# A change to a kernel

A Trainium2 kernel in raw Bass. Each change is traced through the code before it is run; then its result is given, and at the end why.

## The inputs

From the reference program:

~~~python
kernel_name = 'mk_cond_seq_d4_seqx_r2_28f49e'
~~~

The reference program's inputs, by name, type and shape:

~~~text
x: float32 [8, 512, 512]
cond_2048: float32 [8, 1024]
cond_1024: float32 [8, 512]
mask_BxS_ik0: int32 [8, 512]
mask_BxSx1_fk1: float32 [8, 512, 1]
mask_BxS_ff1: float32 [8, 512]
L0_cond_norm_scale: float32 [512]
L0_cond_norm_bias: float32 [512]
L0_cond_Wq: float32 [512, 512]
L0_cond_bq: float32 [512]
L0_cond_Wk: float32 [512, 512]
L0_cond_bk: float32 [512]
L0_cond_Wv: float32 [512, 512]
L0_cond_bv: float32 [512]
L0_cond_film_emb_W: float32 [1024, 1024]
L0_cond_film_emb_b: float32 [1024]
L0_cond_film_norm_scale: float32 [512]
L0_cond_film_norm_bias: float32 [512]
L0_cond_film_out_W: float32 [512, 512]
L0_cond_film_out_b: float32 [512]
L1_cond_ln_w: float32 [512]
L1_cond_ln_b: float32 [512]
L1_cond_Wq: float32 [512, 512]
L1_cond_bq: float32 [512]
L1_cond_Wk: float32 [512, 512]
L1_cond_bk: float32 [512]
L1_cond_Wv: float32 [512, 512]
L1_cond_bv: float32 [512]
L1_cond_W_emb: float32 [1024, 1024]
L1_cond_b_emb: float32 [1024]
L1_cond_ln2_w: float32 [512]
L1_cond_ln2_b: float32 [512]
L1_cond_W_out: float32 [512, 512]
L1_cond_b_out: float32 [512]
L2_cond_norm_w: float32 [512]
L2_cond_norm_b: float32 [512]
L2_cond_q_w: float32 [512, 512]
L2_cond_q_b: float32 [512]
L2_cond_k_w: float32 [512, 512]
L2_cond_k_b: float32 [512]
L2_cond_v_w: float32 [512, 512]
L2_cond_v_b: float32 [512]
L2_cond_emb_w: float32 [1024, 1024]
L2_cond_emb_b: float32 [1024]
L2_cond_sb_norm_w: float32 [512]
L2_cond_sb_norm_b: float32 [512]
L2_cond_out_w: float32 [512, 512]
L2_cond_out_b: float32 [512]
L3_cond_norm1_g: float32 [512]
L3_cond_norm1_b: float32 [512]
L3_cond_norm2_g: float32 [512]
L3_cond_norm2_b: float32 [512]
L3_cond_Wx: float32 [1024, 512]
L3_cond_bx: float32 [1024]
L3_cond_Wz: float32 [1024, 512]
L3_cond_bz: float32 [1024]
L3_cond_Wf: float32 [512, 1024]
L3_cond_bf: float32 [512]
L3_cond_Wada: float32 [1536, 1024]
L3_cond_bada: float32 [1536]
L3_cond_Wc1: float32 [1024, 1024]
L3_cond_bc1: float32 [1024]
L3_cond_Wc2: float32 [1024, 1024]
L3_cond_bc2: float32 [1024]
L3_cond_Wdbc1: float32 [96, 1024]
L3_cond_Wdt1: float32 [1024, 64]
L3_cond_bdt1: float32 [1024]
L3_cond_Alog1: float32 [1024, 16]
L3_cond_Dp1: float32 [1024]
L3_cond_Wdbc2: float32 [96, 1024]
L3_cond_Wdt2: float32 [1024, 64]
L3_cond_bdt2: float32 [1024]
L3_cond_Alog2: float32 [1024, 16]
L3_cond_Dp2: float32 [1024]
~~~

## The kernel

This version passes the check below. Parts that the changes do not touch are left out, as marked.

~~~python
import concourse.bass as bass
from concourse import mybir
from contextlib import ExitStack
F32 = mybir.dt.float32
I32 = mybir.dt.int32
ALU = mybir.AluOpType
ACT = mybir.ActivationFunctionType
AX = mybir.AxisListType
P = 128
B = 8
T = 512
D = 512
# ... lines 13 to 15 left out
TT = T // P
DT = D // P
ET = E // P
EPS = 1e-5
NEG = -1.0e30
SP_CAP = 40.0
NW, NB, BQ, BK, FS, FH, N2W, N2B = range(8)
# ... lines 23 to 26 left out
        for name, n, engine in plan:
            self.first[name] = len(self.by)
            self.by += [engine] * n
        for engine in set(self.by):
            self.per[engine] = self.by.count(engine)
        self.n = len(self.by)
    def full(self, b, name, k=0):
        return (b + 1) * self.n + self.first[name] + k + 1
    def drained(self, b, name, k=0):
        at = self.first[name] + k
        engine = self.by[at]
        return engine, (b + 1) * self.per[engine] + self.by[: at + 1].count(engine)
    def before(self, b, name, k, ring):
        at = self.first[name] + k - ring
# ... lines 41 to 43 left out
        engine = self.by[at + self.n]
        return engine, b * self.per[engine] + self.by[: at + self.n + 1].count(engine)
def absent(stages, eng, semaphore, by, b, first, n=1):
    plan = stages.plan
    at = [i[0] for i in plan].index(first)
    count = lambda part: sum(k for _, k, engine in part if by in ("pe", engine))
    if not count(plan[at:at + n]):
        return
    before = (b + 1) * count(plan) + count(plan[:at])
# ... lines 53 to 55 left out
class LayerSemaphores:
    def __init__(self, nc):
        self.nc, self.held = nc, []
    def take(self, name):
        self.held.append(self.nc.alloc_semaphore(name=name))
        return self.held[-1]
# ... lines 62 to 67 left out
        sb = lambda n, s, t=F32: ctx.enter_context(nc.sbuf_tensor("pro_" + n, s, t))
        sem = lambda n: sems.take("pro_" + n)
        cond = sb("cond", [B, E])
        ident = sb("ident", [P, P])
        silu_t = sb("silu_t", [P, ET, B])
        w_mod = [sb(f"w_mod{i}", [P, ET, 512]) for i in range(2)]
        cols = sb("cols", [P, 3, 8 * DT])
# ... lines 75 to 79 left out
        rows = [sb(f"rows{i}", [B, 512]) for i in range(2)]
# ... lines 81 to 90 left out
        full, drained, mod_step, ada_ready = sem("full"), sem("drained"), sem("mod_step"), sem("ada_ready")
# ... lines 92 to 131 left out
            def _(act):
                act.wait_ge(loaded, 96)
                act.activation(cond[:, :], cond[:, :], ACT.Silu).then_inc(silu_ready, 1)
                for i in range(2 * ET):
                    act.wait_ge(tile_full, i + 1)
                    if i >= 2:
                        act.wait_ge(stored[i % 2], 16 * (i // 2))
                    act.activation(wz_tile[i % 2][:, :], banks[6 + i % 2][:, :], ACT.Copy).then_inc(tile_ready, 1)
# ... lines 140 to 163 left out
                def turn(i):
                    pe.wait_ge(fused_ready, i + 1)
                    if i >= 2:
                        pe.wait_ge(tile_ready, i - 1)
                    for k in range(DT):
                        last = pe.transpose(banks[6 + i % 2][:, k * P:(k + 1) * P],
                                            wz_all[i // ET][:, i % ET, k * P:(k + 1) * P], ident[:, :])
                    last.then_inc(tile_full, 1)
# ... lines 172 to 275 left out
def attention_layer(nc, sems, d, mod_all, banks, layer, x_in, x_out):
    H = (16, 8, 16)[layer]
    dh = D // H
# ... lines 279 to 289 left out
        return banks[(4 if name in ("V", "YT", "K", "Q") else 0) + k]
    pre = f"l{layer}_"
    HG = 4
    NG = H // HG
    UNITS = TT * H
    with ExitStack() as ctx:
        sb = lambda n, s, t=F32: ctx.enter_context(nc.sbuf_tensor(pre + n, s, t))
        sem = lambda n: sems.take(pre + n)
        w = [sb(f"w{i}", [P, DT, D]) for i in range(4)]
        cols = sb("cols", [P, 8 * DT])
        rows = sb("rows", [P, 3, D])
        ident = sb("ident", [P, P])
        block_mask = sb("block_mask", [P, P])
        minus_half = sb("minus_half", [P, TT])
        keep_in = sb("keep_in", [P, B * TT], I32 if layer == 0 else F32)
        keep = sb("keep", [P, B * TT])
        mask_in = [sb(f"mask_in{j}", [P, T], I32 if layer == 0 else F32) for j in range(2)]
        mask_add = sb("mask_add", [P, T])
        x = [sb(f"x{j}", [P, TT, D]) for j in range(2)]
        out = [sb(f"out{j}", [P, TT, D]) for j in range(2)]
        xn = sb("xn", [P, TT, D])
        xn_t = sb("xn_t", [P, DT, T])
        k_t = sb("k_t", [P, DT, T])
        v_tm = sb("v_tm", [P, TT, D])
        q_t = sb("q_t", [P, DT, T])
        stats = sb("stats", [P, TT, 6])
        mv = sb("mv", [P, TT, 2])
        rstd = sb("rstd", [P, TT])
        y_stats = sb("y_stats", [P, TT, 6])
        y_mv = sb("y_mv", [P, TT, 2])
        y_rstd = sb("y_rstd", [P, TT])
# ... lines 321 to 323 left out
        q_sum = sb("q_sum", [P, TT, H])
        if linear:
            k_tm, q_tm, y = (sb(n, [P, TT, D]) for n in ("k_tm", "q_tm", "y"))
            h_t = sb("h_t", [P, DT, T])
            attn = sb("attn", [P, DT, P])
        else:
            prob = sb("prob", [P, 2 * HG, T])
            prob_t = sb("prob_t", [P, 2, HG, TT, T])
            y_t = sb("y_t", [P, DT, T])
            y, h_t = prob[:, 0:TT, :], prob[:, TT:2 * TT, :]
            s_max = sb("s_max", [P, TT * H])
        const_loaded, const_ready, passed = sem("const_loaded"), sem("const_ready"), sem("passed")
        half_ready = sem("half_ready")
        w_ready = [sem(f"w_ready{i}") for i in range(4)]
        x_loaded = [sem(f"x_loaded{j}") for j in range(2)]
        mask_loaded = [sem(f"mask_loaded{j}") for j in range(2)]
        x_stored = [sem(f"x_stored{j}") for j in range(2)]
        psum_full = sem("psum_full")
        drained = {"act": sem("act_drained"), "dve": sem("dve_drained")}
        mask_ready, stats_ready, mv_ready = sem("mask_ready"), sem("stats_ready"), sem("mv_ready")
        var_ready, rstd_ready, xn_ready, xb_ready = sem("var_ready"), sem("rstd_ready"), sem("xn_ready"), sem("xb_ready")
# ... lines 345 to 347 left out
        q_sum_ready, v_ready, out_ready = sem("q_sum_ready"), sem("v_ready"), sem("out_ready")
        y_stats_ready, y_mv_ready, y_var_ready = sem("y_stats_ready"), sem("y_mv_ready"), sem("y_var_ready")
        y_rstd_ready, yn_ready = sem("y_rstd_ready"), sem("yn_ready")
        s_full, s_drained, p_ready = sem("s_full"), sem("s_drained"), sem("p_ready")
        pt_full, pt_ready, pv_done, y_drained = sem("pt_full"), sem("pt_ready"), sem("pv_done"), sem("y_drained")
# ... lines 353 to 366 left out
        def wait_drained(b, name, k):
            engine, count = st.drained(b, name, k)
            return drained[engine], count
# ... lines 370 to 393 left out
            def scores(g):
                quad, t = g // TT, g % TT
                for i in range(HG):
                    if g > 0:
                        pe.wait_ge(s_drained, b * UNITS + g * HG + i - HG + 1)
                    head = slice(dh * i, dh * (i + 1))
                    pe.matmul(banks[i][:, :], q_t[head, quad, t * P:(t + 1) * P], k_t[head, quad, :],
                              start=True, stop=True).then_inc(s_full, 1)
# ... lines 402 to 409 left out
            def values(quad):
                pe.wait_ge(pt_ready, b * UNITS + (quad + 1) * TT * HG)
                if quad >= 2:
                    pe.wait_ge(y_drained, b * DT + quad - 1)
                for m in range(TT):
                    for i in range(HG):
                        h = quad * HG + i
                        last = pe.matmul(banks[6 + quad % 2][dh * i:dh * (i + 1), :], v_tm[:, m, h * dh:(h + 1) * dh],
                                         prob_t[:, quad % 2, i, m, :], start=(m == 0), stop=(m == TT - 1))
                last.then_inc(pv_done, 1)
# ... lines 420 to 433 left out
            def exps(g):
                for i in range(HG):
                    u = g * HG + i
                    act.wait_ge(s_drained, b * UNITS + u + 1)
                    h = (g // TT) * HG + i
                    act.activation(prob[:, u % (2 * HG), :], prob[:, u % (2 * HG), :], ACT.Exp, scale=-1.0,
                                   bias=s_max[:, u:u + 1],
                                   accum_out=q_sum[:, g % TT, h:h + 1]).then_inc(p_ready, 1)
# ... lines 442 to 444 left out
            def scores(g):
                for i in range(HG):
                    u = g * HG + i
                    dve.wait_ge(s_full, b * UNITS + u + 1)
                    if u >= 2 * HG:
                        dve.wait_ge(pt_full, b * UNITS + u - 2 * HG + 1)
                    dve.sem_inc(passed, 1)
                    dve.tensor_tensor_reduce(out=prob[:, u % (2 * HG), :], in0=banks[i][:, :],
                                             in1=mask_add[:, :], op0=ALU.add, op1=ALU.min, scale=-1.0,
                                             scalar=3.0e38, accum_out=s_max[:, u:u + 1]).then_inc(s_drained, 1)
            def y_copy(quad):
                dve.wait_ge(pv_done, b * NG + quad + 1)
                dve.tensor_copy(y_t[:, quad, :], banks[6 + quad % 2][:, :]).then_inc(y_drained, 1)
# ... lines 458 to 481 left out
        with nc.Block() as block:
# ... lines 483 to 492 left out
                def load(b, j):
                    sp.dma_start(x[j][:, :, :], x_in[b].rearrange("(t p) n -> p t n", p=P)).then_inc(x_loaded[j], 16)
                    sp.dma_start(mask_in[j][:, :], d[f"mask{layer}"][b].broadcast_to([P, T])).then_inc(mask_loaded[j], 16)
# ... lines 496 to 523 left out
                def norms(b, pair, j):
                    pool.wait_ge(mv_ready, (b + 1) * TT)
                    pool.sem_inc(passed, 1)
                    pool.tensor_scalar(rstd[:, :], mv[:, :, 1], EPS, 0.0, ALU.add, ALU.add).then_inc(var_ready, 1)
                    pool.wait_ge(var_ready, b + 1)
                    pool.tensor_tensor(rstd[:, :], rstd[:, :], minus_half[:, :], ALU.pow).then_inc(rstd_ready, 1)
                    pool.wait_ge(x_stored[j], pair * 16 + 16)
                    pool.sem_inc(passed, 1)
                    pool.wait_ge(xn_ready, (b + 1) * TT)
                    pool.tensor_tensor(out[j][:, :, :], x[j][:, :, :],
                                       rows[:, 2, :].unsqueeze(1).broadcast_to([P, TT, D]), ALU.add
                                       ).then_inc(xb_ready, 1)
# ... lines 536 to 549 left out
                def drain(b, name, k, out, func, **kw):
                    act.wait_ge(psum_full, st.full(b, name, k))
                    act.activation(out, bank_of(name, k)[:, :], func, **kw).then_inc(drained["act"], 1)
# ... lines 553 to 671 left out
            def _(dve):
# ... lines 673 to 679 left out
                col = lambda v, k: cols[:, v * DT + k:v * DT + k + 1]
                def norm_stats(b, src, out, agg, stats_sem, agg_sem):
                    for t in range(TT):
                        dve.bn_stats(out[:, t, :], src[:, t, :]).then_inc(stats_sem, 1)
                    for t in range(TT):
                        dve.wait_ge(stats_sem, b * TT + t + 1)
                        dve.sem_inc(passed, 1)
                        dve.bn_aggr(agg[:, t, :], out[:, t, :]).then_inc(agg_sem, 1)
                def mask(b, pair, j):
                    dve.wait_ge(mask_loaded[j], pair * 16 + 16)
                    if layer == 0:
                        dve.tensor_scalar(mask_add[:, :], mask_in[j][:, :], 1.0, NEG, ALU.is_equal, ALU.mult
                                          ).then_inc(mask_ready, 1)
                    else:
                        dve.tensor_scalar(mask_add[:, :], mask_in[j][:, :], 1.0, 1.0e6, ALU.subtract, ALU.mult
                                          ).then_inc(mask_ready, 1)
                def norms(b, pair, j):
                    if linear:
                        mask(b, pair, j)
                    dve.wait_ge(x_loaded[j], pair * 16 + 16)
                    norm_stats(b, x[j], stats, mv, stats_ready, mv_ready)
                    dve.wait_ge(rstd_ready, b + 1)
                    if not isinstance(b, int) or b > 0:
                        dve.wait_ge(psum_full, st.full(b - 2, "T", DT - 1))
                    for t in range(TT):
                        dve.tensor_scalar(xn[:, t, :], x[j][:, t, :], mv[:, t, 0:1], rstd[:, t:t + 1],
                                          ALU.subtract, ALU.mult).then_inc(xn_ready, 1)
# ... lines 707 to 710 left out
                        dve.scalar_tensor_tensor(k_t[:, k, :], bank_of("K", k)[:, :], col(BK, k), mask_add[:, :],
                                                 ALU.add, ALU.add).then_inc(drained["dve"], 1)
# ... lines 713 to 720 left out
                        dve.tensor_tensor(q_tm[:, t, :], bank_of("Q", t)[:, :], rows[:, 0, :], ALU.add
                                          ).then_inc(drained["dve"], 1)
# ... lines 723 to 728 left out
                def body(b, pair, j, last):
# ... lines 730 to 743 left out
                        dve.tensor_tensor(v_tm[:, t, :], bank_of("V", t)[:, :], rows[:, 1, :], ALU.add
                                          ).then_inc(drained["dve"], 1)
# ... lines 746 to 748 left out
                    if linear:
# ... lines 750 to 754 left out
                        dve.wait_ge(q_sum_ready, 2 * b + 1)
                        dve.reciprocal(q_sum[:, :, :], q_sum[:, :, :]).then_inc(q_sum_ready, 1)
                        for g in range(DT):
                            dve.wait_ge(psum_full, st.full(b, "A", g))
                            if layer == 0:
                                ins = dve.tensor_tensor(attn[:, g, :], bank_of("A", g)[:, 0:P], block_mask[:, :],
                                                        ALU.mult)
                            else:
                                ins = dve.scalar_tensor_tensor(attn[:, g, :], bank_of("A", g)[:, 0:P],
                                                               k_sum[:, g:g + 1], block_mask[:, :], ALU.mult, ALU.mult)
                            ins.then_inc(drained["dve"], 1)
                        dve.wait_ge(q_sum_ready, 2 * b + 2)
                        for t in range(TT):
                            dve.wait_ge(psum_full, st.full(b, "Y", t))
                            dve.tensor_tensor(y[:, t, :].rearrange("p (h e) -> p h e", e=dh),
                                              bank_of("Y", t)[:, :].rearrange("p (h e) -> p h e", e=dh),
                                              q_sum[:, t, :].unsqueeze(2).broadcast_to([P, H, dh]), ALU.mult
                                              ).then_inc(drained["dve"], 1)
                        dve.wait_ge(*wait_drained(b, "Y", TT - 1))
                    else:
                        dve.wait_ge(mask_ready, b + 2)
                        attention_dve(dve, b)
                    norm_stats(b, y, y_stats, y_mv, y_stats_ready, y_mv_ready)
                    dve.wait_ge(y_rstd_ready, b + 1)
                    for t in range(TT):
                        dve.tensor_scalar(y[:, t, :], y[:, t, :], y_mv[:, t, 0:1], y_rstd[:, t:t + 1],
                                          ALU.subtract, ALU.mult).then_inc(yn_ready, 1)
                    if last:
                        absent(st, dve, drained["dve"], "dve", b, "T", 2)
                        absent(st, dve, drained["dve"], "dve", b, "Q", 1)
                    elif linear:
                        next_k(b)
                        next_q(b)
                    dve.wait_ge(xb_ready, b + 1)
                    for t in range(TT):
                        dve.wait_ge(psum_full, st.full(b, "O", t))
                        dve.tensor_tensor(out[j][:, t, :], bank_of("O", t)[:, :], out[j][:, t, :], ALU.add
                                          ).then_inc(drained["dve"], 1)
                    dve.wait_ge(*wait_drained(b, "O", TT - 1))
                    dve.sem_inc(out_ready, TT)
                first = [i[0] for i in plan].index("T")
                absent(st, dve, drained["dve"], "dve", -1, plan[0][0], first)
                norms(0, 0, 0)
                if linear:
                    next_k(-1)
# ... lines 800 to 805 stand in the diff
        sem = lambda n: sems.take("fr_" + n)
        two = range(2)
        ident = sb("ident", [P, P])
        wx = sb("wx", [P, DT, E])
        w_dbc = sb("w_dbc", [P, 2, DT, 96])
        b_bias = sb("b_bias", [P, 2, 96])
        c_bias = sb("c_bias", [R + N, 2])
        bf_row = sb("bf_row", [P, D])
        minus_half = sb("minus_half", [P, TT])
        x = [sb(f"x{j}", [P, TT, D]) for j in two]
        ada = [sb(f"ada{j}", [P, 3, D]) for j in two]
        xs = [sb(f"xs{j}", [P, TT, D]) for j in two]
        xn = [sb(f"xn{j}", [P, TT, D]) for j in two]
        resid = sb("resid", [P, TT, D])
        xn_t = [sb(f"xn_t{j}", [P, DT, T]) for j in two]
        mx = sb("mx", [P, ET, T])
        dbc = [sb(f"dbc{s}", [R + N, T]) for s in two]
        b_tm = sb("b_tm", [P, TT, 2, N])
        stats = sb("stats", [P, TT, 6])
        mv = sb("mv", [P, TT, 2])
        rstd = sb("rstd", [P, TT])
# ... lines 827 to 829 left out
        cols = mod_all["ssm_cols"]
        const_loaded, half_ready = sem("const_loaded"), sem("half_ready")
        x_loaded, ada_loaded = [sem(f"x_loaded{j}") for j in two], [sem(f"ada_loaded{j}") for j in two]
        stats_ready, mv_ready, var_ready, rstd_ready = sem("stats"), sem("mv"), sem("var"), sem("rstd")
        stats2_ready, mv2_ready, var2_ready, rstd2_ready = sem("stats2"), sem("mv2"), sem("var2"), sem("rstd2")
        norm_ready, scale_ready, xs_ready, xn_ready = sem("norm"), sem("scale"), sem("xs"), sem("xn")
# ... lines 836 to 840 left out
        with nc.Block() as block:
            @block.sync
            def _(sp):
                sp.dma_start(ident[:, :], d["ident"]).then_inc(const_loaded, 16)
                sp.dma_start(b_bias[:, :, :].rearrange("p s n -> p (s n)"), d["dbc_bias_d"].broadcast_to([P, 192])
                             ).then_inc(const_loaded, 16)
                for s in range(2):
                    sp.dma_start(c_bias[:, s:s + 1], d["dbc_bias_d"][:, s * 96:s * 96 + R + N].rearrange("o n -> n o")
                                 ).then_inc(const_loaded, 16)
                sp.dma_start(bf_row[:, :], d["bf_row"].broadcast_to([P, D])).then_inc(const_loaded, 16)
                sp.dma_start(w_dbc[:, :, :, :].rearrange("p s k n -> p (s k n)"), d["wdbc_d"]).then_inc(const_loaded, 16)
                def load(b):
                    sp.dma_start(x[b % 2][:, :, :], x_in[b].rearrange("(t p) n -> p t n", p=P)
                                 ).then_inc(x_loaded[b % 2], 16)
                    sp.dma_start(ada[b % 2][:, :, :].rearrange("p r n -> p (r n)"),
                                 d["ada_d"][b:b + 1, :].broadcast_to([P, 3 * D])).then_inc(ada_loaded[b % 2], 16)
# ... lines 857 to 885 left out
            def _(pool):
# ... lines 887 to 894 left out
                def residual(b):
                    rows = lambda row: row.unsqueeze(1).broadcast_to([P, TT, D])
# ... lines 897 to 912 left out
            def _(act):
                act.wait_ge(const_loaded, 7 * 16)
                for b in range(B):
                    for k in range(DT):
                        act.wait_ge(t_full, b * DT + k + 1)
                        if k == 0 and b >= 2:
                            act.wait_ge(xn_stored, (b - 1) * 16)
                        act.activation(xn_t[b % 2][:, k, :], banks[k % 2], ACT.Identity, scale=cols[:, G2 + k:G2 + k + 1],
                                       bias=cols[:, B2 + k:B2 + k + 1]).then_inc(t_drained, 1)
                    for m in range(ET):
                        act.wait_ge(mx_full, b * ET + m + 1)
                        if m == 0 and b >= 1:
                            act.wait_ge(mx_stored, b * 32)
                        act.activation(mx[:, m, :], banks[6 + m % 2], ACT.Silu, bias=cols[:, BX + m:BX + m + 1]
                                       ).then_inc(mx_ready, 1)
            @block.tensor
            def _(pe):
# ... lines 930 to 965 left out
            def _(dve):
# ... lines 967 to 1018 left out
def scan_layer(nc, sems, d, mod_all, wide, x_out):
# ... lines 1020 to 1026 left out
    with ExitStack() as ctx:
        sb = lambda n, s: ctx.enter_context(nc.sbuf_tensor("sc_" + n, s, F32))
        sem = lambda n: sems.take("sc_" + n)
        two = range(2)
        ident = sb("ident", [P, P])
# ... lines 1032 to 1039 left out
        xn_t = sb("xn_t", [P, DT, T])
# ... lines 1041 to 1058 left out
        cols, bzc = mod_all["ssm_cols"], mod_all["bzc"]
# ... lines 1060 to 1062 left out
        const_loaded, const_ready, cap_ready = sem("const_loaded"), sem("const_ready"), sem("cap_ready")
# ... lines 1064 to 1071 left out
        z_full, z_direct, du_ready, turned, du_t_ready = sem("z_full"), sem("z_direct"), sem("du_ready"), sem("turned"), sem("du_t_ready")
# ... lines 1073 to 1075 left out
        o_full, o_drained, out_ready = sem("o_full"), sem("o_drained"), sem("out_ready")
        with nc.Block() as block:
# ... lines 1078 to 1296 left out
            def _(pe):
# ... lines 1298 to 1324 left out
                def turn(slot):
                    pe.wait_ge(du_ready, slot + 1)
                    for k in range(4):
                        last = pe.transpose(s_bank[:, k * P:(k + 1) * P], du[:, k::4], ident[:, :])
                    last.then_inc(turned, 1)
                def inputs(chunk):
# ... lines 1331 to 1338 left out
                    for k in range(4):
                        for i in range(2):
                            rows = slice(i * 64, (i + 1) * 64)
# ... lines 1342 to 1348 left out
                def sums(quad, h):
# ... lines 1350 to 1354 left out
                    for i in range(2):
                        n = 2 * h + i
                        for g in range(2):
                            to = (g + i) % 2
                            ins = pe.matmul(acc[g][to * 64:(to + 1) * 64, :], half[g * 64:(g + 1) * 64, :],
# ... lines 1360 to 1411 left out
            def _(dve):
# ... lines 1413 to 1449 left out
                def scans(chunk):
                    slot, quad = chunk // 8, chunk // 2
                    s = slot // 8 % 2
                    order = slice(None, None, -1 if s else 1)
# ... lines 1454 to 1457 left out
                    for i in range(2):
                        step = chunk * 2 + i
                        dve.wait_ge(decay_ready, step + 1)
                        dve.tensor_tensor_scan(state[quad % STATES][:, step % 4, order], decay[step % DECAYS][:, order],
                                               pair[:, i, order], 0.0, ALU.mult, ALU.add).then_inc(scanned, 1)
# ... lines 1463 to 1480 left out
def program(nc, d, out):
    with ExitStack() as ctx:
        wide = [ctx.enter_context(nc.psum_tensor(f"wide{i}", [P, 1024], F32)) for i in range(4)]
        banks = [wide[i // 2][:, (i % 2) * 512:(i % 2 + 1) * 512] for i in range(8)]
        sb = lambda n, s: ctx.enter_context(nc.sbuf_tensor(n, s, F32))
        mod_all = {"gain": sb("gain", [P, 3, DT, B]), "shift": sb("shift", [P, 3, DT, B]),
                   "ssm_cols": sb("ssm_cols", [P, 72]), "bzc": sb("bzc", [P, 16])}
        d = dict(d)
        for name, shape in (("wz_tiles", [2 * ET, P, D]), ("wdbc_d", [P, 2 * DT * 96]), ("dbc_bias_d", [1, 192]),
                            ("ada_d", [B, 3 * D]), ("x1", [B, T, D]), ("x2", [B, T, D]), ("x3", [B, T, D]),
                            ("resid_d", [B, T, D]), ("xn_d", [B, P, DT * T]), ("mx_d", [B, ET, P, T]),
                            ("dlt_d", [B, 2, R, T]), ("c_d", [B, 2, N, T]), ("b_d", [B, T, 2 * N])):
            d[name] = nc.dram_tensor(name, shape, F32, kind="Internal").ap()
        cols_loaded = ctx.enter_context(nc.semaphore("cols_loaded"))
        with nc.Block() as block:
            @block.sync
            def _(sp):
                sp.dma_start(mod_all["ssm_cols"][:, :], d["ssm_cols"]).then_inc(cols_loaded, 16)
                sp.wait_ge(cols_loaded, 16)
        sems = LayerSemaphores(nc)
        prologue(nc, sems, d, mod_all, banks)
        sems.clear()
        attention_layer(nc, sems, d, mod_all, banks, 0, d["x"], d["x1"])
# ... lines 1504 to 1510 stand in the diff
        scan_layer(nc, sems, d, mod_all, wide, out)
def kernel(**inputs):
    import numpy as np
    import concourse.bacc as bacc
    from concourse.bass_utils import run_bass_kernel_spmd
    v = {k: np.asarray(a) for k, a in inputs.items()}
    col = lambda a: a.reshape(-1, P).T
    layers = [
        dict(n="L0_cond_", nw="norm_scale", nb="norm_bias", wq="Wq", wk="Wk", wv="Wv", wo="film_out_W", bq="bq",
             bk="bk", bv="bv", bo="film_out_b", mw="film_emb_W", mb="film_emb_b", n2w="film_norm_scale",
             n2b="film_norm_bias"),
        dict(n="L1_cond_", nw="ln_w", nb="ln_b", wq="Wq", wk="Wk", wv="Wv", wo="W_out", bq="bq", bk="bk", bv="bv",
             bo="b_out", mw="W_emb", mb="b_emb", n2w="ln2_w", n2b="ln2_b"),
        dict(n="L2_cond_", nw="norm_w", nb="norm_b", wq="q_w", wk="k_w", wv="v_w", wo="out_w", bq="q_b", bk="k_b",
             bv="v_b", bo="out_b", mw="emb_w", mb="emb_b", n2w="sb_norm_w", n2b="sb_norm_b"),
# ... lines 1526 to 1528 left out
    arrays = {
        "x": v["x"],
        "cond": v["cond_2048"],
        "ident": np.eye(P, dtype=np.float32),
        "block_masks": np.stack([np.kron(np.eye(P // w), np.ones((w, w))) for w in (32, 64)], 1).astype(np.float32),
        "att_w": np.stack([np.stack([g(l, k) for k in ("wq", "wk", "wv", "wo")]) for l in layers]),
        "mod_w": np.stack([g(l, "mw") for l in layers]),
        "att_cols": np.stack([np.concatenate([col(a) for a in (g(l, "nw"), g(l, "nb"), g(l, "bq"), g(l, "bk"),
                                                               g(l, "mb")[:D], g(l, "mb")[D:], g(l, "n2w"),
# ... lines 1538 to 1568 left out
~~~

## The check

Each version is built for the chip and then run in the instruction-level simulator with its race detector on. The run must end, and the outputs must be finite and agree with the reference within bounds. A version can fail by a data race, a semaphore race, a deadlock, NaN or inf, wrong values, a read of memory that it has not written, or a refusal by the build. The simulator fills memory that was never written with NaN and refuses most reads of bytes that still belong to an earlier tile. The race detector takes semaphore waits and drains, with what follows from them, as order. Queue order serves between TensorE's matmuls and transposes, except in the row-tile case below; on another engine it does not order a compute instruction's write after an earlier compute instruction's read, whatever the distance. It also counts as data races, when nothing orders them, two engines on one PSUM bank and 32-partition quadrant, reads included; two matmuls from different row tiles of one tiling mode into one bank and quadrant; and two Pool instructions in which different Q7 cores both read or both write the same 16 partitions, the cores being counted from each operand's start partition. A wait on an engine's compute instruction covers its earlier compute instructions. Most reads of SBUF or PSUM bytes last written under another tensor's name are refused, padding included.

## Change 1, to the kernel above

~~~diff
--- before.py
+++ after.py
@@ -800,6 +800,423 @@
                     next_q(-1)
                 absent(st, dve, drained["dve"], "dve", -1, "O", 1)
                 batches(dve, body)
+def softmax_layer(nc, sems, d, mod_all, banks, x_in, x_out):
+    layer, H = 2, 16
+    dh = D // H
+    HG = 4
+    GROUPS = (H // HG) * TT
+    STEPS = B * GROUPS
+    PT_RING = 2
+    ENGINE = {"YT": "dve", "T": "act", "K": "act", "TY": "act", "Q": "act", "O": "dve", "V": "dve"}
+    s_banks, t_banks, v_bank, f_bank = banks[0:4], banks[4:6], banks[6], banks[7]
+    order = [(name, 0, k) for name in ("T", "K", "Q", "V") for k in range(4)]
+    start, slots = len(order), {}
+    for b in range(B):
+        around = [("YT", b - 1), ("T", b + 1), ("K", b + 1), ("TY", b - 1), ("Q", b + 1), ("O", b - 1), ("V", b + 1)]
+        mine = [(name, c, k) for name, c in around for k in range(4)]
+        for i, part in enumerate(mine):
+            if 0 <= part[1] < B:
+                at = i * 2 * GROUPS // len(mine)
+                slots.setdefault((b * GROUPS + at // 2, at % 2), []).append(part)
+                order.append(part)
+    order += [(name, B - 1, k) for name in ("YT", "TY", "O") for k in range(4)]
+    place = {part: i for i, part in enumerate(order)}
+    def full(name, b, k):
+        return place[name, b, k] + 1
+    def drained_count(at):
+        engine = ENGINE[order[at][0]]
+        return engine, sum(ENGINE[p[0]] == engine for p in order[:at + 1])
+    with ExitStack() as ctx:
+        sb = lambda n, s: ctx.enter_context(nc.sbuf_tensor("l2_" + n, s, F32))
+        sem = lambda n: sems.take("l2_" + n)
+        two = range(2)
+        w = [sb(f"w{i}", [P, DT, D]) for i in range(4)]
+        cols = sb("cols", [P, 8 * DT])
+        rows = sb("rows", [P, 2, D])
+        ident = sb("ident", [P, P])
+        minus_half = sb("minus_half", [P, TT])
+        keep = sb("keep", [P, B * TT])
+        mask_in = sb("mask_in", [P, T])
+        mask_add = [sb(f"mask_add{j}", [P, T]) for j in two]
+        x = sb("x", [P, TT, D])
+        out = [sb(f"out{j}", [P, TT, D]) for j in two]
+        xn = sb("xn", [P, TT, D])
+        xn_t = sb("xn_t", [P, DT, T])
+        k_t = [sb(f"k_t{j}", [P, DT, T]) for j in two]
+        q_t = [sb(f"q_t{j}", [P, DT, T]) for j in two]
+        v_tm = [sb(f"v_tm{j}", [P, TT, D]) for j in two]
+        prob = sb("prob", [P, 2 * HG, T])
+        prob_t = sb("prob_t", [P, PT_RING, HG, TT * P])
+        y_t = sb("y_t", [P, DT, T])
+        y = sb("y", [P, TT, D])
+        h_t = sb("h_t", [P, DT, T])
+        s_max = sb("s_max", [P, 2 * HG])
+        q_sum = [sb(f"q_sum{j}", [P, TT, H]) for j in two]
+        stats = sb("stats", [P, TT, 6])
+        mv = sb("mv", [P, TT, 2])
+        rstd = sb("rstd", [P, TT])
+        y_stats = sb("y_stats", [P, TT, 6])
+        y_mv = sb("y_mv", [P, TT, 2])
+        y_rstd = sb("y_rstd", [P, TT])
+        const_loaded, half_ready = sem("const_loaded"), sem("half_ready")
+        w_ready = [sem(f"w_ready{i}") for i in range(4)]
+        x_loaded, mask_loaded = sem("x_loaded"), sem("mask_loaded")
+        x_stored = [sem(f"x_stored{j}") for j in two]
+        f_full, drained = sem("f_full"), {"act": sem("f_act"), "dve": sem("f_dve")}
+        s_full, s_drained, p_ready, pt_full = sem("s_full"), sem("s_drained"), sem("p_ready"), sem("pt_full")
+        pt_ready = [sem("pt_dve"), sem("pt_act")]
+        pv_done, y_drained = sem("pv_done"), sem("y_drained")
+        mask_ready, stats_ready, mv_ready, var_ready = sem("mask_ready"), sem("stats"), sem("mv"), sem("var")
+        rstd_ready, xn_ready, xb_ready, v_ready = sem("rstd"), sem("xn"), sem("xb"), sem("v_ready")
+        y_stats_ready, y_mv_ready, y_var_ready = sem("y_stats"), sem("y_mv"), sem("y_var")
+        y_rstd_ready, yn_ready, q_sum_ready, out_ready = sem("y_rstd"), sem("yn"), sem("q_sum"), sem("out_ready")
+        def wait_drained(eng, name, b, k):
+            engine, count = drained_count(place[name, b, k])
+            eng.wait_ge(drained[engine], count)
+        with nc.Block() as block:
+            @block.sync
+            def _(sp):
+                sp.dma_start(cols[:, :], d["att_cols"][:, layer, :]).then_inc(const_loaded, 16)
+                sp.dma_start(rows[:, :, :].rearrange("p r n -> p (r n)"),
+                             d["att_rows"][layer:layer + 1, D:3 * D].broadcast_to([P, 2 * D])).then_inc(const_loaded, 16)
+                sp.dma_start(ident[:, :], d["ident"]).then_inc(const_loaded, 16)
+                sp.dma_start(keep[:, :], d["mask2_t"]).then_inc(const_loaded, 16)
+                def load(b):
+                    sp.dma_start(x[:, :, :], x_in[b].rearrange("(t p) n -> p t n", p=P)).then_inc(x_loaded, 16)
+                def load_mask(b):
+                    sp.dma_start(mask_in[:, :], d["mask2"][b].broadcast_to([P, T])).then_inc(mask_loaded, 16)
+                load(0)
+                load_mask(0)
+                for i in (1, 0, 2):
+                    sp.dma_start(w[i][:, :, :], d["att_w"][layer, i].rearrange("(k p) n -> p k n", p=P)
+                                 ).then_inc(w_ready[i], 16)
+                sp.wait_ge(xb_ready, 1)
+                load(1)
+                sp.dma_start(w[3][:, :, :], d["att_w"][layer, 3].rearrange("(k p) n -> p k n", p=P)
+                             ).then_inc(w_ready[3], 16)
+                for b in range(B):
+                    if b + 1 < B:
+                        sp.wait_ge(mask_ready, b + 1)
+                        load_mask(b + 1)
+                    if b >= 1:
+                        sp.wait_ge(out_ready, b * TT)
+                        sp.dma_start(x_out[b - 1].rearrange("(t p) n -> p t n", p=P), out[(b - 1) % 2][:, :, :]
+                                     ).then_inc(x_stored[(b - 1) % 2], 16)
+                    if b + 2 < B:
+                        sp.wait_ge(xb_ready, b + 2)
+                        load(b + 2)
+                sp.wait_ge(out_ready, B * TT)
+                sp.dma_start(x_out[B - 1].rearrange("(t p) n -> p t n", p=P), out[(B - 1) % 2][:, :, :]
+                             ).then_inc(x_stored[(B - 1) % 2], 16)
+                for j in range(2):
+                    sp.wait_ge(x_stored[j], B // 2 * 16)
+            @block.gpsimd
+            def _(pool):
+                pool.memset(minus_half[:, :], -0.5).then_inc(half_ready, 1)
+                pool.wait_ge(half_ready, 1)
+                pool.wait_ge(const_loaded, 4 * 16)
+                def norms(b):
+                    pool.wait_ge(mv_ready, (b + 1) * TT)
+                    pool.tensor_scalar(rstd[:, :], mv[:, :, 1], EPS, 0.0, ALU.add, ALU.add).then_inc(var_ready, 1)
+                    pool.wait_ge(var_ready, b + 1)
+                    pool.tensor_tensor(rstd[:, :], rstd[:, :], minus_half[:, :], ALU.pow).then_inc(rstd_ready, 1)
+                    if b >= 2:
+                        pool.wait_ge(x_stored[b % 2], b // 2 * 16)
+                    pool.wait_ge(xn_ready, (b + 1) * TT)
+                    pool.tensor_tensor(out[b % 2][:, :, :], x[:, :, :],
+                                       rows[:, 1, :].unsqueeze(1).broadcast_to([P, TT, D]), ALU.add
+                                       ).then_inc(xb_ready, 1)
+                def y_norms(b):
+                    pool.wait_ge(y_mv_ready, (b + 1) * TT)
+                    pool.tensor_scalar(y_rstd[:, :], y_mv[:, :, 1], EPS, 0.0, ALU.add, ALU.add).then_inc(y_var_ready, 1)
+                    pool.wait_ge(y_var_ready, b + 1)
+                    pool.tensor_tensor(y_rstd[:, :], y_rstd[:, :], minus_half[:, :], ALU.pow).then_inc(y_rstd_ready, 1)
+                norms(0)
+                for b in range(1, B):
+                    if b >= 2:
+                        y_norms(b - 2)
+                    norms(b)
+                y_norms(B - 2)
+                y_norms(B - 1)
+            @block.scalar
+            def _(act):
+                act.wait_ge(const_loaded, 4 * 16)
+                col = lambda v, k: cols[:, v * DT + k:v * DT + k + 1]
+                def drain(name, b, k):
+                    if ENGINE[name] != "act":
+                        return
+                    act.wait_ge(f_full, full(name, b, k))
+                    if name == "T":
+                        ins = act.activation(xn_t[:, k, :], f_bank, ACT.Identity, scale=col(NW, k), bias=col(NB, k))
+                    elif name == "K":
+                        ins = act.activation(k_t[b % 2][:, k, :], f_bank, ACT.Identity, bias=col(BK, k))
+                    elif name == "Q":
+                        ins = act.activation(q_t[b % 2][:, k, :], f_bank, ACT.Identity, bias=col(BQ, k))
+                    else:
+                        ins = act.activation(h_t[:, k, :], f_bank, ACT.Silu, scale=mod_all["gain"][:, layer, k, b:b + 1],
+                                             bias=mod_all["shift"][:, layer, k, b:b + 1])
+                    ins.then_inc(drained["act"], 1)
+                def exps(step, i):
+                    u = step * HG + i
+                    b, g = step // GROUPS, step % GROUPS
+                    h = (g // TT) * HG + i
+                    act.wait_ge(s_drained, u + 1)
+                    act.activation(prob[:, u % (2 * HG), :], prob[:, u % (2 * HG), :], ACT.Exp, scale=-1.0,
+                                   bias=s_max[:, u % (2 * HG):u % (2 * HG) + 1],
+                                   accum_out=q_sum[b % 2][:, g % TT, h:h + 1]).then_inc(p_ready, 1)
+                def turned(step, i):
+                    u = step * HG + i
+                    act.wait_ge(pt_full, u + 1)
+                    if step >= PT_RING:
+                        act.wait_ge(pv_done, step - PT_RING + 1)
+                    act.activation(prob_t[:, step % PT_RING, i, :], t_banks[u % 2], ACT.Copy).then_inc(pt_ready[1], 1)
+                for part in order[:start]:
+                    drain(*part)
+                for i in range(HG):
+                    exps(0, i)
+                for step in range(STEPS):
+                    more = step + 1 < STEPS
+                    if more:
+                        exps(step + 1, 0)
+                        exps(step + 1, 1)
+                    for part in slots.get((step, 0), []):
+                        drain(*part)
+                    turned(step, 2)
+                    if more:
+                        exps(step + 1, 2)
+                    turned(step, 3)
+                    if more:
+                        exps(step + 1, 3)
+                    for part in slots.get((step, 1), []):
+                        drain(*part)
+                for k in range(4):
+                    drain("TY", B - 1, k)
+            @block.tensor
+            def _(pe):
+                pe.wait_ge(const_loaded, 4 * 16)
+                wq, wk, wv, wo = w
+                def filler(name, b, k):
+                    at = place[name, b, k]
+                    if at >= 1:
+                        engine, count = drained_count(at - 1)
+                        pe.wait_ge(drained[engine], count)
+                    if name == "YT":
+                        if k == 0:
+                            pe.wait_ge(y_drained, (b + 1) * DT)
+                        for i in range(4):
+                            last = pe.transpose(f_bank[:, i * P:(i + 1) * P], y_t[:, i, k * P:(k + 1) * P], ident[:, :])
+                    elif name == "T":
+                        if k == 0:
+                            pe.wait_ge(xn_ready, (b + 1) * TT)
+                        for i in range(4):
+                            last = pe.transpose(f_bank[:, i * P:(i + 1) * P], xn[:, i, k * P:(k + 1) * P], ident[:, :])
+                    elif name == "TY":
+                        if k == 0:
+                            pe.wait_ge(yn_ready, (b + 1) * TT)
+                        for i in range(4):
+                            last = pe.transpose(f_bank[:, i * P:(i + 1) * P], y[:, i, k * P:(k + 1) * P], ident[:, :])
+                    elif name in ("K", "Q"):
+                        weight = wk if name == "K" else wq
+                        if b == 0:
+                            pe.wait_ge(w_ready[1 if name == "K" else 0], 16)
+                        for i in range(DT):
+                            last = pe.matmul(f_bank, weight[:, i, k * P:(k + 1) * P], xn_t[:, i, :],
+                                             start=(i == 0), stop=(i == DT - 1))
+                    else:
+                        src, weight = (xn_t, wv) if name == "V" else (h_t, wo)
+                        if b == 0:
+                            pe.wait_ge(w_ready[2 if name == "V" else 3], 16)
+                        for i in range(DT):
+                            last = pe.matmul(f_bank, src[:, i, k * P:(k + 1) * P], weight[:, i, :],
+                                             start=(i == 0), stop=(i == DT - 1))
+                    last.then_inc(f_full, 1)
+                def scores(step):
+                    b, g = step // GROUPS, step % GROUPS
+                    quad, t = g // TT, g % TT
+                    if g == 0:
+                        wait_drained(pe, "K", b, DT - 1)
+                        wait_drained(pe, "Q", b, DT - 1)
+                    for i in range(HG):
+                        if step > 0:
+                            pe.wait_ge(s_drained, (step - 1) * HG + i + 1)
+                        head = slice(dh * i, dh * (i + 1))
+                        pe.matmul(s_banks[i], q_t[b % 2][head, quad, t * P:(t + 1) * P], k_t[b % 2][head, quad, :],
+                                  start=True, stop=True).then_inc(s_full, 1)
+                def turn(step, i):
+                    u = step * HG + i
+                    pe.wait_ge(p_ready, u + 1)
+                    if i >= 2:
+                        pe.wait_ge(pt_ready[0], step * 2 + i - 1)
+                    elif step >= 1:
+                        pe.wait_ge(pt_ready[1], step * 2 - 1 + i)
+                    for m in range(TT):
+                        last = pe.transpose(t_banks[u % 2][:, m * P:(m + 1) * P],
+                                            prob[:, u % (2 * HG), m * P:(m + 1) * P], ident[:, :])
+                    last.then_inc(pt_full, 1)
+                def values(step):
+                    b, g = step // GROUPS, step % GROUPS
+                    quad, t = g // TT, g % TT
+                    if g == 0:
+                        pe.wait_ge(v_ready, (b + 1) * TT)
+                    for j in range(2):
+                        pe.wait_ge(pt_ready[j], 2 * (step + 1))
+                    if t == 0 and step >= TT:
+                        pe.wait_ge(y_drained, step // TT)
+                    for m in range(TT):
+                        for i in range(HG):
+                            h = quad * HG + i
+                            last = pe.matmul(v_bank[dh * i:dh * (i + 1), t * P:(t + 1) * P],
+                                             v_tm[b % 2][:, m, h * dh:(h + 1) * dh],
+                                             prob_t[:, step % PT_RING, i, m * P:(m + 1) * P],
+                                             start=(m == 0), stop=(m == TT - 1))
+                    last.then_inc(pv_done, 1)
+                for part in order[:start]:
+                    filler(*part)
+                scores(0)
+                for step in range(STEPS):
+                    if step + 1 < STEPS:
+                        scores(step + 1)
+                    turn(step, 0)
+                    turn(step, 1)
+                    for part in slots.get((step, 0), []):
+                        filler(*part)
+                    turn(step, 2)
+                    turn(step, 3)
+                    if step >= 1:
+                        values(step - 1)
+                    for part in slots.get((step, 1), []):
+                        filler(*part)
+                values(STEPS - 1)
+                for name in ("YT", "TY", "O"):
+                    for k in range(4):
+                        if name == "O" and k == 0:
+                            wait_drained(pe, "TY", B - 1, DT - 1)
+                        filler(name, B - 1, k)
+            @block.vector
+            def _(dve):
+                dve.wait_ge(const_loaded, 4 * 16)
+                def mask(b):
+                    dve.wait_ge(mask_loaded, (b + 1) * 16)
+                    dve.tensor_scalar(mask_add[b % 2][:, :], mask_in[:, :], 1.0, 1.0e6, ALU.subtract, ALU.mult
+                                      ).then_inc(mask_ready, 1)
+                def norm_stats(b):
+                    dve.wait_ge(x_loaded, (b + 1) * 16)
+                    for t in range(TT):
+                        dve.bn_stats(stats[:, t, :], x[:, t, :]).then_inc(stats_ready, 1)
+                    for t in range(TT):
+                        dve.wait_ge(stats_ready, b * TT + t + 1)
+                        dve.bn_aggr(mv[:, t, :], stats[:, t, :]).then_inc(mv_ready, 1)
+                def normed(b):
+                    dve.wait_ge(rstd_ready, b + 1)
+                    if b >= 1:
+                        dve.wait_ge(f_full, full("T", b - 1, DT - 1))
+                    for t in range(TT):
+                        dve.tensor_scalar(xn[:, t, :], x[:, t, :], mv[:, t, 0:1], rstd[:, t:t + 1],
+                                          ALU.subtract, ALU.mult).then_inc(xn_ready, 1)
+                def y_norm_stats(b):
+                    wait_drained(dve, "YT", b, TT - 1)
+                    for t in range(TT):
+                        dve.bn_stats(y_stats[:, t, :], y[:, t, :]).then_inc(y_stats_ready, 1)
+                    for t in range(TT):
+                        dve.wait_ge(y_stats_ready, b * TT + t + 1)
+                        dve.bn_aggr(y_mv[:, t, :], y_stats[:, t, :]).then_inc(y_mv_ready, 1)
+                def y_normed(b):
+                    dve.wait_ge(y_rstd_ready, b + 1)
+                    for t in range(TT):
+                        dve.tensor_scalar(y[:, t, :], y[:, t, :], y_mv[:, t, 0:1], y_rstd[:, t:t + 1],
+                                          ALU.subtract, ALU.mult).then_inc(yn_ready, 1)
+                def inverse_sums(b):
+                    dve.wait_ge(p_ready, (b + 1) * GROUPS * HG)
+                    dve.reciprocal(q_sum[b % 2][:, :, :], q_sum[b % 2][:, :, :]).then_inc(q_sum_ready, 1)
+                def drain(name, b, k):
+                    if ENGINE[name] != "dve":
+                        return
+                    dve.wait_ge(f_full, full(name, b, k))
+                    if name == "YT":
+                        dve.wait_ge(q_sum_ready, b + 1)
+                        dve.tensor_tensor(y[:, k, :].rearrange("p (h e) -> p h e", e=dh),
+                                          f_bank.rearrange("p (h e) -> p h e", e=dh),
+                                          q_sum[b % 2][:, k, :].unsqueeze(2).broadcast_to([P, H, dh]), ALU.mult
+                                          ).then_inc(drained["dve"], 1)
+                    elif name == "V":
+                        dve.tensor_tensor(v_tm[b % 2][:, k, :], f_bank, rows[:, 0, :], ALU.add
+                                          ).then_inc(drained["dve"], 1)
+                        wait_drained(dve, "V", b, k)
+                        dve.tensor_scalar(v_tm[b % 2][:, k, :], v_tm[b % 2][:, k, :],
+                                          keep[:, b * TT + k:b * TT + k + 1], None, ALU.mult).then_inc(v_ready, 1)
+                    else:
+                        dve.wait_ge(xb_ready, b + 1)
+                        dve.tensor_tensor(out[b % 2][:, k, :], f_bank, out[b % 2][:, k, :], ALU.add
+                                          ).then_inc(drained["dve"], 1)
+                        wait_drained(dve, "O", b, k)
+                        dve.sem_inc(out_ready, 1)
+                def maxima(step, i):
+                    u = step * HG + i
+                    b = step // GROUPS
+                    dve.wait_ge(s_full, u + 1)
+                    if step >= 2:
+                        dve.wait_ge(pt_full, u - 2 * HG + 1)
+                    if step % GROUPS == 0 and i == 0:
+                        dve.wait_ge(mask_ready, b + 1)
+                    dve.tensor_tensor_reduce(out=prob[:, u % (2 * HG), :], in0=s_banks[i], in1=mask_add[b % 2][:, :],
+                                             op0=ALU.add, op1=ALU.min, scale=-1.0, scalar=3.0e38,
+                                             accum_out=s_max[:, u % (2 * HG):u % (2 * HG) + 1]).then_inc(s_drained, 1)
+                def turned(step, i):
+                    u = step * HG + i
+                    dve.wait_ge(pt_full, u + 1)
+                    if step >= PT_RING:
+                        dve.wait_ge(pv_done, step - PT_RING + 1)
+                    dve.tensor_copy(prob_t[:, step % PT_RING, i, :], t_banks[u % 2]).then_inc(pt_ready[0], 1)
+                def y_copy(quad):
+                    dve.wait_ge(pv_done, (quad + 1) * TT)
+                    if quad >= TT:
+                        dve.wait_ge(f_full, full("YT", quad // TT - 1, TT - 1))
+                    dve.tensor_copy(y_t[:, quad % DT, :], v_bank).then_inc(y_drained, 1)
+                mask(0)
+                norm_stats(0)
+                normed(0)
+                for part in order[:start]:
+                    drain(*part)
+                for i in range(HG):
+                    maxima(0, i)
+                for step in range(STEPS):
+                    b, g = step // GROUPS, step % GROUPS
+                    more = step + 1 < STEPS
+                    if g == 0 and b >= 1:
+                        inverse_sums(b - 1)
+                    if more:
+                        maxima(step + 1, 0)
+                        maxima(step + 1, 1)
+                    turned(step, 0)
+                    if more:
+                        maxima(step + 1, 2)
+                    turned(step, 1)
+                    if more:
+                        maxima(step + 1, 3)
+                    for part in slots.get((step, 0), []):
+                        drain(*part)
+                    if g == 0 and b + 1 < B:
+                        norm_stats(b + 1)
+                    if g == 1 and b + 1 < B:
+                        normed(b + 1)
+                    if g == 3 and b >= 1:
+                        y_norm_stats(b - 1)
+                    if g == 5 and b >= 1:
+                        y_normed(b - 1)
+                    if g == 8 and b + 1 < B:
+                        mask(b + 1)
+                    if g % TT == 0 and step >= TT:
+                        y_copy(step // TT - 1)
+                    for part in slots.get((step, 1), []):
+                        drain(*part)
+                y_copy(B * DT - 1)
+                inverse_sums(B - 1)
+                for k in range(4):
+                    drain("YT", B - 1, k)
+                y_norm_stats(B - 1)
+                y_normed(B - 1)
+                for k in range(4):
+                    drain("O", B - 1, k)
 def front_layer(nc, sems, d, mod_all, banks, x_in):
     with ExitStack() as ctx:
         sb = lambda n, s: ctx.enter_context(nc.sbuf_tensor("fr_" + n, s, F32))
@@ -1504,7 +1921,7 @@
         sems.clear()
         attention_layer(nc, sems, d, mod_all, banks, 1, d["x1"], d["x2"])
         sems.clear()
-        attention_layer(nc, sems, d, mod_all, banks, 2, d["x2"], d["x3"])
+        softmax_layer(nc, sems, d, mod_all, banks, d["x2"], d["x3"])
         sems.clear()
         front_layer(nc, sems, d, mod_all, banks, d["x3"])
         sems.clear()
~~~

### Trace

1. The diff, hunk by hunk.
 - Hunk 1 adds `softmax_layer`: SBUF tensors under "l2_", semaphores under "l2_", and PSUM as `s_banks` (0-3), `t_banks` (4-5), `v_bank` (6) and `f_bank` (7). A Python list `order` and a dict `slots` place filler parts YT, T, K, TY, Q, O, V between attention steps. There are five engine programs: sync, gpsimd, scalar, tensor, vector.
 - Hunk 2 replaces `attention_layer(..., 2, d["x2"], d["x3"])` by `softmax_layer(...)`.

2. Constants: `TT = DT = 4`, `H = 16`, `dh = 32`, `HG = 4`, `GROUPS = 16`, `STEPS = 128`. The "l2_" names stay unique, since layer 2 no longer goes through `attention_layer`.

3. Space, in KiB per partition: w 32, rows 4, mask_in 2, mask_add 4, x 8, out 16, xn 8, xn_t 8, k_t 16, q_t 16, v_tm 16, prob 16, prob_t 16, y_t 8, y 8, h_t 8, plus about 2 of small tensors. That is about 188, plus about 1 for `mod_all`. The Trainium skill's SBUF page leaves about 208 usable, so it fits.

4. Do the score matmuls put two row tiles in one bank? Head i uses rows 32i and writes `s_banks[i]`, so each row tile has its own bank. Reuse waits on `s_drained >= (step - 1) * HG + i + 1`, the previous step's reader of that bank. In `values` the four heads are column tiles of `v_bank`, in different quadrants. The skill's PSUM page makes zero regions per bank and quadrant, and each t group closes before the next t starts, so no partial sum is lost.

5. `t_banks[u % 2]`: turn(step, 2) waits `pt_ready[0] >= 2*step + 1`, the Vector copy of (step, 0). turn(step, 0) waits `pt_ready[1] >= 2*step - 1`, the Scalar copy of (step-1, 2). With step = 5 these are 11 and 9, both exact. The bank is free each time.

6. `prob` and `s_max`, ring of 8: `maxima` for u waits `pt_full >= u - 7`, so the transpose of u-8 is done. That transpose waited on `p_ready`, so the Exp that read `s_max` is done as well. `prob_t`, ring of 2: both copies wait `pv_done >= step - 1`, which is values(step-2). Closed.

7. The start parts (T, K, Q, V of batch 0): each filler waits for the drain of `order[at - 1]`, so `f_bank` has one user at a time. K k=0 waits for T k=3 on Scalar, so `xn_t` is written before it is read. V's drain waits for itself before the in-place multiply by `keep`. Nothing fails here. The line that loads `mask2_t` names an input whose host-side definition is left out.

8. Input handover: `load(1)` follows `xb_ready >= 1`, which follows `xn_ready >= 4`; both readers of `x` are then done. `norm_stats(1)` waits `x_loaded >= 32`. `normed(1)` waits for the last T of batch 0 before overwriting `xn`. Ordered.

9. Where do the slots fall? With b = 1, `mine` has 28 parts and `at = i * 32 // 28`. Part i = 0 is ("YT", 0, 0), with at = 0, so it is in `slots[(16, 0)]`. Parts 1, 2, 3 give at = 1, 2, 3, that is (16, 1), (17, 0), (17, 1). For b = 0 the YT, TY and O parts have c = -1 and are skipped, so steps 0 to 15 carry only T, K, Q, V of batch 1. Q's last i = 19 gives at = 21, step 10, so scores(16), issued in step 15, finds K and Q drained. Steps 0 to 15 close.

10. Check `v_bank` on the early trips. TensorE issues `values(step - 1)` in iteration `step`, after turn(step, 3). values(4), in iteration 5, waits `y_drained >= 1`. The Vector engine issues y_copy(0) in iteration 4, waiting `pv_done >= 4`, which is values(3) in iteration 4. That advances. y_copy(1) is in iteration 8 and y_copy(2) in iteration 12. So on entering iteration 16, `y_drained` is at most 3.

11. Can the first YT filler start? TensorE in iteration 16 issues scores(17), turn(16, 0), turn(16, 1), then `for part in slots.get((step, 0), [])`, which is filler("YT", 0, 0). It executes `pe.wait_ge(y_drained, (b + 1) * DT)` with b = 0, so it needs 4. The fourth increment is y_copy(3), which begins with `dve.wait_ge(pv_done, (quad + 1) * TT)`, needing 16.

12. Who makes `pv_done` 16? The sixteenth increment is values(15). TensorE issues that in iteration 16 at `values(step - 1)`, which stands after the slot-0 fillers and after turn(16, 2) and turn(16, 3). TensorE's wait therefore precedes, in its own stream, the matmuls that must satisfy it. `pv_done` stands at 15, from values(14) in iteration 15.

13. Could the queue pass it? The skill's tensor page gives the engine only a pull-ahead of LDWEIGHTS, with MATMULs in program order, so values(15) cannot run past that wait. No other engine increments `pv_done`, and only `y_copy` increments `y_drained`.

14. The Vector side closes a second cycle. In iteration 16 it runs inverse_sums(0), the maxima of step 17, turned(16, 0), turned(16, 1), then drain("YT", 0, 0) from slot (16, 0). That waits `f_full >= full("YT", 0, 0)`, which only the blocked filler raises. `y_copy(step // TT - 1)`, that is y_copy(3), stands later, after the slot-0 drains. So Vector waits on TensorE while TensorE waits on Vector, even apart from step 12.

15. Does anything reach iteration 16 earlier in a blocked state? inverse_sums(0) needs `p_ready >= 64`; Scalar's exps(15, ...) are issued in its iteration 14, so it passes. Scalar then stops at turned(16, 2), waiting for a `pt_full` that TensorE never raises. Gpsimd has passed norms(1) and waits for `y_mv_ready`. Sync waits for `out_ready >= 4`.

16. Remaining places, briefly. In the tail, YT for batch 7 comes after values(127), and Vector runs y_copy(31) before draining it, so that part is in the right order. O after TY has an explicit `wait_drained`. Only the in-loop placement at the first half-slot of a batch is wrong, and it would recur at step 32 and later.

17. Weighing: steps 4 to 8 show no race, unwritten read or illegal operand in the layer's first 16 steps, and step 3 shows no space refusal. The block at iteration 16 holds on every schedule, because TensorE needs `y_drained` 4 before it can issue the values(15) that y_copy(3) depends on. The forecast is a hang in the new layer, with batch 0's output never stored.

Verdict before the run: it deadlocks (chance of passing: 2 in 100).

### Result

The version deadlocked.

~~~text
DeadlockException: Deadlock detected!
simulate(): machine quiescent with 17 timeline(s) still parked — deadlock:
  Core 0: DVE waits for PE, PE waits for DVE.
  The program has branches, so an instruction said to be still to come may never run.
  Core 0: DVE is stuck at I-16047 (EventSemaphore, just before kernel.py:1137): l2_f_full (Sem111) is 32 and must be >= 33. PE I-9035 (Matmult, kernel.py:1007) would add 1, but comes 3 instructions after I-9032, where PE is stuck; 191 more instructions would add to it.
  Core 0: PE is stuck at I-9032 (Matmult, kernel.py:1007)
~~~

## Trying a fix

Steps 11, 12 and 14 found it: `l2_f_full` 32, needed 33, is `full("YT", 0, 0)`, parked at PE I-9032. Flooring `at` at 1 puts this filler behind values(15). Pool repeats the slip: `y_norms(b - 2)` precedes the `rstd` that `normed` needs two iterations before `y_norm_stats`.

~~~diff
--- before.py
+++ after.py
@@ -817,5 +817,5 @@
         for i, part in enumerate(mine):
             if 0 <= part[1] < B:
-                at = i * 2 * GROUPS // len(mine)
+                at = max(1, i * 2 * GROUPS // len(mine))
                 slots.setdefault((b * GROUPS + at // 2, at % 2), []).append(part)
                 order.append(part)
@@ -922,4 +922,5 @@
                     pool.tensor_tensor(rstd[:, :], rstd[:, :], minus_half[:, :], ALU.pow).then_inc(rstd_ready, 1)
                     if b >= 2:
+                        y_norms(b - 2)
                         pool.wait_ge(x_stored[b % 2], b // 2 * 16)
                     pool.wait_ge(xn_ready, (b + 1) * TT)
@@ -934,6 +935,4 @@
                 norms(0)
                 for b in range(1, B):
-                    if b >= 2:
-                        y_norms(b - 2)
                     norms(b)
                 y_norms(B - 2)
~~~

In slot (16, 1), values(15) and y_copy(3) precede YT on TensorE and Vector. Pool now raises `rstd_ready` 3 for normed(2) in iteration 17, serves y_norms(0) after iteration 19, and only then awaits batch 0's store; putting y_norms(0) behind that store would deadlock again. Filler order, counts and space are unchanged. Left-out host lines and values never yet compared are the remaining risk, a modest one. Chance of passing: 85 in 100.

The patched version passed the check.

The pass bears out that the patched schedule closes; it was not run on a chip. The patch cures the fault: YT k = 0 now follows values(15) and `y_copy(3)` in their streams, and no wait is dropped. It leaves the first half-slot of each batch after batch 0 without a filler; YT k = 0, which stood alone there (iteration 16's slot 0 for the first), now shares the next half-slot with k = 1. No run tested either mend alone, so the Pool reorder's need rests on the code.

## Why change 1 failed

A wait can end only if its producer does not stand behind it in the same stream, directly or through another engine. The rule comes from the code's wait order, with the skill's statement that MATMULs keep program order. Before the change, Vector ran `attention_dve(dve, b)` to its end ahead of that batch's `norm_stats` on `y`. A chip would hang too (not run): the skill's hang page lists unsatisfiable waits.

The trace in hindsight. The forecast was right. Steps 10 to 14 decided it; their counts hold when recomputed.

Step 16 is false: "Only the in-loop placement at the first half-slot of a batch is wrong". Pool's order is wrong as well, and step 15 even recorded Gpsimd waiting for `y_mv_ready`, with norms(2) still behind that wait. The patched version lacks both faults.

Step 7 touched a left-out line for `mask2_t`; the verdict did not rest on it. The failing run settles that the build accepts the layer and that the run reaches `l2_f_full` 32; it stopped before the Pool order could block.

To carry over. When an interleaved schedule places a consumer in a slot, check in each engine's own issue order, Pool included, that the producer it waits for does not stand behind that wait, directly or through another engine; start with the first batch in which all the parts appear. After finding one cycle, run the other engines' orders through the same batch.
